# A change to a kernel

A Trainium2 kernel in Tile. Each change is traced through the code before it is run; then its result is given, and at the end why.

## The inputs

From the reference program:

~~~python
kernel_name = 'mk_conv_preact_d2_conv_nchw512_769f76'
~~~

The reference program's inputs, by name, type and shape:

~~~text
x: float32 [2, 512, 64, 64]
L0_conv_dw_w: float32 [512, 1, 3, 3]
L0_conv_dw_b: float32 [512]
L0_conv_ln_g: float32 [512]
L0_conv_ln_b: float32 [512]
L0_conv_off_w: float32 [512, 288]
L0_conv_off_b: float32 [288]
L0_conv_mask_w: float32 [512, 144]
L0_conv_mask_b: float32 [144]
L0_conv_in_w: float32 [512, 512]
L0_conv_in_b: float32 [512]
L0_conv_out_w: float32 [512, 512]
L0_conv_out_b: float32 [512]
L1_conv_Wq: float32 [64, 512]
L1_conv_Wk: float32 [64, 512]
L1_conv_Wv: float32 [512, 512]
L1_conv_align_w: float32 [64]
L1_conv_Wfc: float32 [512, 512]
L1_conv_bfc: float32 [512]
L1_conv_gamma: float32 [512]
L1_conv_beta: float32 [512]
~~~

## The kernel

This version passes the check below. Parts that the changes do not touch are left out, as marked.

~~~python
from collections import deque
from contextlib import ExitStack
import concourse.bass as bass
import concourse.tile as tile
from concourse import mybir
from concourse.masks import make_identity
from concourse._compat import with_exitstack
F32 = mybir.dt.float32
I32 = mybir.dt.int32
AF = mybir.ActivationFunctionType
ALU = mybir.AluOpType
AX = mybir.AxisListType
PSUM = bass.MemoryType.PSUM
DRAM = bass.MemoryType.DRAM
P = 128
NB = 2
C = 512
KB = C // P
H = W = 64
S = H * W
WP = W + 2
NPOS = WP * WP
XPL = 4420
G = 16
CG = C // G
NP = 9
GP = G * NP
CH = 512
NCH = S // CH
ROWS = CH // W
NT = S // P
NQ = NPOS // P
QLAST = NQ * P
CORNERS = (0, 1, WP, WP + 1)
DQ = 64
RND = 12582912.0
EPS = 1e-5
@with_exitstack
def general_path(ctx: ExitStack, tc: tile.TileContext, t_in: dict, out: bass.AP):
# ... lines 40 to 42 left out
    const = ctx.enter_context(tc.tile_pool(name="const", bufs=1))
    dram = ctx.enter_context(tc.tile_pool(name="dram", bufs=1, space=DRAM))
    tables = [dram.tile([NPOS * G, 4 * CG], F32, name=f"table{n}") for n in range(NB)]
    x1_d = [dram.tile([NCH, P, KB, CH], F32, name=f"x1_{n}") for n in range(NB)]
    c0_d = dram.tile([NCH, P, KB, CH], F32, name="c0")
    def load(name, shape, src=None, pool=const):
        t = pool.tile(shape, F32, name=f"{name}_sb")
        nc.sync.dma_start(t, t_in[name] if src is None else src)
        return t
    def load_w(name, cols, pool):
        return load(name, [P, KB, cols], t_in[name].rearrange("(kb p) m -> p kb m", p=P), pool)
    gmat = load("gmat", [P, P])
    ident = const.tile([P, P], F32, name="ident")
    make_identity(nc, ident)
    eps = const.tile([P, 1], F32, name="eps")
    nc.vector.memset(eps, EPS)
    stats2 = [const.tile([P, KB, NCH, 6], F32, name=f"stats2_{n}") for n in range(NB)]
    def group_norm(mv, k, small, psum):
        p1 = psum.tile([P, CH], F32, tag="st", name="gn_p1")
        nc.tensor.matmul(p1[:, : 2 * k], gmat, mv.rearrange("p k s -> p (k s)"), start=True, stop=True)
        gm = small.tile([P, k, 2], F32, name=f"gn_gm{k}")
        nc.vector.tensor_copy(gm.rearrange("p k s -> p (k s)"), p1[:, : 2 * k])
        d = small.tile([P, k], F32, name=f"gn_d{k}")
        nc.vector.tensor_sub(d, mv[:, :, 0], gm[:, :, 0])
        nc.vector.tensor_mul(d, d, d)
        p2 = psum.tile([P, CH], F32, tag="st", name="gn_p2")
        nc.tensor.matmul(p2[:, :k], gmat, d, start=True, stop=True)
        var = small.tile([P, k], F32, name=f"gn_var{k}")
        nc.vector.tensor_add(var, gm[:, :, 1], p2[:, :k])
        nc.scalar.activation(var, var, AF.Sqrt, bias=eps)
        sc = small.tile([P, k], F32, name=f"gn_sc{k}")
        nc.vector.reciprocal(sc, var)
        bi = small.tile([P, k], F32, name=f"gn_bi{k}")
        nc.vector.scalar_tensor_tensor(bi, gm[:, :, 0], -1.0, sc, ALU.mult, ALU.mult)
        return sc, bi
    with ExitStack() as l0:
        wp = l0.enter_context(tc.tile_pool(name="l0w", bufs=1))
        big = l0.enter_context(tc.tile_pool(name="l0big", bufs=4))
        cv = l0.enter_context(tc.tile_pool(name="l0conv", bufs=2))
        gp = l0.enter_context(tc.tile_pool(name="l0gather", bufs=4))
        sm = l0.enter_context(tc.tile_pool(name="l0small", bufs=2))
        ps = l0.enter_context(tc.tile_pool(name="l0ps", bufs=2, space=PSUM))
        xp = wp.tile([P, KB, XPL], F32, name="xp")
        for kb in range(KB):
# ... lines 87 to 104 left out
        ones = wp.tile([P, P], F32, name="ones_c")
        nc.vector.memset(ones, 1.0 / C)
        def build_table(n):
            for kb in range(KB):
                raw = []
                st = sm.tile([P, 8, 6], F32, name="gn_st")
                for h in range(2):
                    t = big.tile([P, S // 2], F32, tag="big", name="xraw")
# ... lines 113 to 116 left out
                mv = sm.tile([P, 1, 2], F32, name="gn_mv")
# ... lines 118 to 128 left out
            if QLAST < NPOS:
                z = sm.tile([(NPOS - QLAST) * G, 4 * CG], F32, name="zeros")
                nc.vector.memset(z, 0.0)
                nc.sync.dma_start(rows[QLAST * G :, :], z)
            for k in range(NQ):
                quad = big.tile([P, G, 4, CG], F32, tag="big", name="quad")
                for j, d in enumerate(CORNERS):
                    pq = ps.tile([P, C], F32, tag="mm", bufs=4, name="pq")
# ... lines 137 to 151 left out
        feats = {}
        def features(n, ch):
            a = cv.tile([P, KB, CH], F32, tag="conv", name="conv")
            for kb in range(KB):
                acc = a[:, kb, :].rearrange("p (r c) -> p r c", c=W)
                img = xp[:, kb, :NPOS].rearrange("p (r c) -> p r c", c=WP)
                for tap in range(9):
                    r0 = ch * ROWS + tap // 3
                    src = img[:, r0 : r0 + ROWS, tap % 3 : tap % 3 + W]
                    wt = dw_w[:, kb, tap : tap + 1]
                    if tap == 0:
                        nc.vector.tensor_scalar(acc, src, wt, dw_b[:, kb : kb + 1], ALU.mult, ALU.add)
                    else:
                        nc.vector.scalar_tensor_tensor(acc, src, wt, acc, ALU.mult, ALU.add)
                yield
            def mean_over_c(src):
                p = ps.tile([P, CH], F32, tag="st", name="p_mean")
                for kb in range(KB):
                    nc.tensor.matmul(p, ones, src[:, kb, :], start=(kb == 0), stop=(kb == KB - 1))
                return p
            mu = mean_over_c(a)
            nc.vector.tensor_sub(a, a, mu.unsqueeze(1).to_broadcast([P, KB, CH]))
            f = cv.tile([P, KB, CH], F32, tag="feat", name="feat")
            nc.scalar.activation(f, a, AF.Square)
            yield
            var = mean_over_c(f)
            rstd = sm.tile([P, CH], F32, name="rstd", bufs=1)
            nc.scalar.activation(rstd, var, AF.Sqrt, bias=eps)
            nc.vector.reciprocal(rstd, rstd)
            yield
            nc.vector.tensor_mul(a, a, rstd.unsqueeze(1).to_broadcast([P, KB, CH]))
            for kb in range(KB):
                nc.scalar.activation(
                    f[:, kb, :], a[:, kb, :], AF.Gelu,
                    bias=ln_b[:, kb : kb + 1], scale=ln_g[:, kb : kb + 1],
                )
            feats[n, ch] = f
            yield
        points = {}
        def sampling(n, t):
            f = feats[n, t // 4]
            cols = slice((t % 4) * P, (t % 4 + 1) * P)
            po = ps.tile([P, C], F32, tag="mm", bufs=4, name="po")
# ... lines 195 to 198 left out
            xy = sm.tile([P, 2 * GP], F32, name="xy")
# ... lines 200 to 203 left out
            m = sm.tile([P, G, NP], F32, name="m")
# ... lines 205 to 207 left out
            r = sm.tile([P, 2 * GP], F32, name="r")
# ... lines 209 to 211 left out
            pos = sm.tile([P, GP], F32, name="pos", bufs=1)
            nc.vector.scalar_tensor_tensor(pos, r[:, GP:], float(WP), r[:, :GP], ALU.mult, ALU.add)
            idx = sm.tile([P, GP], I32, name="idx")
            nc.vector.scalar_tensor_tensor(idx, pos, float(G), gidx, ALU.mult, ALU.add)
            yield
            sx = sm.tile([P, G], F32, name="sx")
# ... lines 218 to 224 left out
            wt = sm.tile([P, GP, 4], F32, name="wt")
            lo = sm.tile([P, GP], F32, name="lo", bufs=1)
            hi = sm.tile([P, GP], F32, name="hi", bufs=1)
# ... lines 228 to 236 left out
        def step(queue):
            while queue:
                try:
                    next(queue[0])
                    return
                except StopIteration:
                    queue.popleft()
        def drain(queue):
            while queue:
                step(queue)
# ... lines 247 to 250 left out
        for n in range(NB):
            for t in range(NT):
                ch, sub = divmod(t, 4)
                if sub == 0:
                    res = big.tile([P, KB, CH], F32, tag="big", name="res")
                    nc.sync.dma_start(res, x_v[n, :, :, ch * CH : (ch + 1) * CH])
                    dT = big.tile([P, KB, CH], F32, tag="big", name="dT")
# ... lines 258 to 265 left out
                acc = sm.tile([P, G, CG], F32, name="acc")
                for g in range(G):
                    v = gp.tile([P, NP, 4 * CG], F32, name="v")
# ... lines 269 to 282 left out
                pt = ps.tile([P, KB, P], F32, tag="tr", name="p_tr")
# ... lines 284 to 286 left out
                if sub == 3:
                    for cb in range(KB):
                        py = ps.tile([P, C], F32, tag="mm", bufs=4, name="py")
# ... lines 290 to 304 left out
    with ExitStack() as l1:
        xc = l1.enter_context(tc.tile_pool(name="xc", bufs=10))
        bnp = l1.enter_context(tc.tile_pool(name="bnp", bufs=1))
        gamma = load("L1_conv_gamma", [P, KB], None, bnp)
        beta = load("L1_conv_beta", [P, KB], None, bnp)
        bst = bnp.tile([P, KB, NB * NCH, 6], F32, name="bst")
        last = []
        with ExitStack() as at:
            aw = at.enter_context(tc.tile_pool(name="l1w", bufs=1))
            kv = at.enter_context(tc.tile_pool(name="l1kv", bufs=1))
            wk2 = at.enter_context(tc.tile_pool(name="l1work", bufs=2))
            ps = at.enter_context(tc.tile_pool(name="l1ps", bufs=2, space=PSUM))
# ... lines 317 to 321 left out
            ones = aw.tile([P, P], F32, name="ones_k")
            nc.vector.memset(ones, 1.0)
            nmz = aw.tile([P, 4, DQ + 1], F32, name="nmz")
            nc.vector.memset(nmz, 0.0)
            wv = xc.tile([P, KB, C], F32, tag="xc", name="wv")
            nc.sync.dma_start(wv, t_in["L1_conv_Wv"].rearrange("(kb p) m -> p kb m", p=P))
            wc = aw.tile([P, KB, C], F32, name="wc")
            for cb in range(KB):
                pw = ps.tile([P, C], F32, tag="mm", name="pw")
# ... lines 331 to 336 left out
            for n in range(NB):
                mv = wk2.tile([P, KB, 2], F32, name="mv2")
# ... lines 339 to 341 left out
                kT = kv.tile([DQ + 1, S], F32, name="kT")
                nc.vector.memset(kT[DQ : DQ + 1, :], 1.0)
                vt = kv.tile([P, S // P, C], F32, name="vt")
                xs = []
                for ch in range(NCH):
                    xt = xc.tile([P, KB, CH], F32, tag="xc", name="xt")
# ... lines 348 to 354 left out
                    pk = ps.tile([P, CH], F32, tag="mm", name="pk")
# ... lines 356 to 360 left out
                    for sub in range(4):
                        pv = ps.tile([P, C], F32, tag="av", bufs=4, name="pv")
# ... lines 363 to 368 left out
                def queries(qb):
                    pq = ps.tile([P, CH], F32, tag="mm", name="pq")
# ... lines 371 to 374 left out
                    q = wk2.tile([DQ + 1, CH], F32, name="q")
                    nc.scalar.activation(q[:DQ, :], pq[:DQ, :], AF.Tanh)
                    nc.vector.tensor_scalar(q[:DQ, :], q[:DQ, :], al, None, ALU.mult)
                    mx = wk2.tile([P, 4, NCH], F32, name="mx")
                    for qi in range(4):
                        for j in range(NCH):
                            pm = ps.tile([P, CH], F32, tag="mm", name="pm")
# ... lines 382 to 387 left out
                    pn = ps.tile([P, CH], F32, tag="mm", name="pn")
# ... lines 389 to 393 left out
                for qb in range(NCH):
                    qn = queries(qb + 1) if qb + 1 < NCH else None
                    av = [ps.tile([P, CH], F32, tag="av", bufs=4, name=f"av{cb}") for cb in range(KB)]
                    tot = wk2.tile([P, CH], F32, name="tot", bufs=1)
                    def probs(kt):
                        pS = ps.tile([P, CH], F32, tag="st", name="pS")
                        nc.tensor.matmul(pS, kT[:, kt * P : (kt + 1) * P], q, start=True, stop=True)
                        e = wk2.tile([P, CH], F32, name="e", bufs=3)
                        nc.scalar.activation(e, pS, AF.Exp)
                        if kt == 0:
                            nc.vector.tensor_copy(tot, e)
                        else:
                            nc.vector.tensor_add(tot, tot, e)
                        return e
# ... lines 408 to 416 left out
                    pr = ps.tile([P, CH], F32, tag="mm", name="pr")
                    nc.tensor.matmul(pr, ones, tot, start=True, stop=True)
                    rin = wk2.tile([P, CH], F32, name="rin", bufs=1)
                    nc.vector.reciprocal(rin, pr)
                    ct = xc.tile([P, KB, CH], F32, tag="xc", name="ct")
                    for cb in range(KB):
                        nc.vector.tensor_mul(ct[:, cb, :], av[cb], rin)
                        pf = ps.tile([P, CH], F32, tag="mm", name="pf")
# ... lines 425 to 438 left out
        fin = l1.enter_context(tc.tile_pool(name="fin", bufs=4))
        bmv = bnp.tile([P, KB, 2], F32, name="bmv")
        for kb in range(KB):
            nc.vector.bn_aggr(bmv[:, kb, :], bst[:, kb, :, :].rearrange("p a b -> p (a b)"))
        bsc = bnp.tile([P, KB], F32, name="bsc")
# ... lines 444 to 446 left out
        bsh = bnp.tile([P, KB], F32, name="bsh")
        nc.vector.tensor_mul(bsh, bmv[:, :, 0], bsc)
        nc.vector.tensor_sub(bsh, beta, bsh)
        for n in reversed(range(NB)):
            for ch in range(NCH):
                xr = fin.tile([P, KB, CH], F32, name="xr")
                nc.sync.dma_start(xr, x1_d[n][ch])
                if n + 1 < NB:
                    ct = fin.tile([P, KB, CH], F32, name="cr")
# ... lines 456 to 465 left out
WIN = W + 4
PR, PC = 4, 8
SY, SX = PR + 4, PC + 4
SN = SY * SX
PX = W // PC
SEL0 = (PR - 1) * SX + PC - 1
NW = 25
NSEQ = NB * NCH
SUM_MAX = 1e20
SCORE_MAX = 40.0
@with_exitstack
def kernel_body(ctx: ExitStack, tc: tile.TileContext, t_in: dict, out: bass.AP):
    nc = tc.nc
    keep = ctx.enter_context(tc.tile_pool(name="keep", bufs=1))
    far = keep.tile([P, NSEQ], F32, name="far")
    sums = keep.tile([P, 2, 4 * G], F32, name="sums")
    nc.vector.memset(sums, 1.0)
    window_path(tc, t_in, out, far, sums)
    with tc.tile_pool(name="flag", bufs=1) as fp, tc.tile_pool(name="flagps", bufs=1, space=PSUM) as fps:
        ident = fp.tile([P, P], F32, name="ident_f")
        make_identity(nc, ident)
        om1 = fp.tile([P, 1], F32, name="om1")
        nc.vector.tensor_reduce(om1, far, AX.X, ALU.max)
        nc.vector.tensor_scalar(om1, om1, 0.0, 2.0, ALU.is_gt, ALU.mult)
        sm1 = fp.tile([P, 1], F32, name="sm1")
# ... lines 491 to 496 left out
        pt = fps.tile([1, P], F32, name="pt_f")
        nc.tensor.transpose(pt, om1, ident)
        om2 = fp.tile([1, 1], F32, name="om2")
        nc.vector.tensor_reduce(om2, pt, AX.X, ALU.max)
        al = fp.tile([DQ, 2], F32, name="al_f")
# ... lines 502 to 504 left out
        pa = fps.tile([1, 1], F32, name="pa_f")
        nc.tensor.matmul(pa, al[:, 1:2], al[:, 0:1], start=True, stop=True)
        nc.vector.tensor_max(om2, om2, pa)
        beyond = keep.tile([1, 1], I32, name="beyond")
# ... lines 509 to 514 left out
def window_path(ctx: ExitStack, tc: tile.TileContext, t_in: dict, out: bass.AP, far: bass.AP, sums: bass.AP):
# ... lines 516 to 518 left out
    const = ctx.enter_context(tc.tile_pool(name="wconst", bufs=1))
    dram = ctx.enter_context(tc.tile_pool(name="wdram", bufs=1, space=DRAM))
    x1_d = [dram.tile([NCH, P, KB, CH], F32, name=f"wx1_{n}") for n in range(NB)]
    c0_d = dram.tile([NCH, P, KB, CH], F32, name="wc0")
    def load(name, shape, src=None, pool=const):
        t = pool.tile(shape, F32, name=f"{name}_sb")
        nc.sync.dma_start(t, t_in[name] if src is None else src)
        return t
    def load_w(name, cols, pool):
        return load(name, [P, KB, cols], t_in[name].rearrange("(kb p) m -> p kb m", p=P), pool)
    gmat = load("gmat", [P, P])
    ident = const.tile([P, P], F32, name="ident")
    make_identity(nc, ident)
    eps = const.tile([P, 1], F32, name="eps")
    nc.vector.memset(eps, EPS)
    stats2 = [const.tile([P, KB, NCH, 6], F32, name=f"stats2_{n}") for n in range(NB)]
    def group_norm_steps(mv, k, small, psum, result):
        p1 = psum.tile([P, CH], F32, tag="mm", name="gn_p1")
        nc.tensor.matmul(p1[:, : 2 * k], gmat, mv.rearrange("p k s -> p (k s)"), start=True, stop=True)
        yield
        gm = small.tile([P, k, 2], F32, name=f"gn_gm{k}")
        nc.vector.tensor_copy(gm.rearrange("p k s -> p (k s)"), p1[:, : 2 * k])
        d = small.tile([P, k], F32, name=f"gn_d{k}")
# ... lines 542 to 544 left out
        p2 = psum.tile([P, CH], F32, tag="mm", name="gn_p2")
        nc.tensor.matmul(p2[:, :k], gmat, d, start=True, stop=True)
        yield
        var = small.tile([P, k], F32, name=f"gn_var{k}")
# ... lines 549 to 551 left out
        sc = small.tile([P, k], F32, name=f"gn_sc{k}")
        nc.vector.reciprocal(sc, var)
        bi = small.tile([P, k], F32, name=f"gn_bi{k}")
        nc.vector.scalar_tensor_tensor(bi, gm[:, :, 0], -1.0, sc, ALU.mult, ALU.mult)
        result += [sc, bi]
    def group_norm(mv, k, small, psum):
        result = []
        for _ in group_norm_steps(mv, k, small, psum, result):
            pass
        return result
    with ExitStack() as l0:
        wp = l0.enter_context(tc.tile_pool(name="w0w", bufs=1))
        io = l0.enter_context(tc.tile_pool(name="w0io", bufs=1))
        cv = l0.enter_context(tc.tile_pool(name="w0conv", bufs=1))
        sm = l0.enter_context(tc.tile_pool(name="w0small", bufs=1))
        ps = l0.enter_context(tc.tile_pool(name="w0ps", bufs=4, space=PSUM))
        xt_d = [dram.tile([WIN, WIN, C], F32, name=f"xt_{n}") for n in range(NB)]
        aw_d = [dram.tile([4 * P, CH], F32, name=f"aw_{i}") for i in range(2)]
        xn = wp.tile([P, KB, ROWS + 2, W], F32, name="xn")
        bt = wp.tile([P, G, 2 * PX, PR * PC], F32, name="bt")
        awT = [wp.tile([P, G, CH // 2], F32, name=f"awT{h}") for h in range(2)]
        img = [t.rearrange("p g q -> p (g q)") for t in awT]
        img += [bt.rearrange("p g q d -> p (g q d)")[:, h * S : (h + 1) * S] for h in range(2)]
        for kb in range(KB):
            for h in range(2):
                eng = nc.sync if h else nc.scalar
                eng.dma_start(img[kb][:, h * (S // 2) : (h + 1) * (S // 2)], x_v[0, :, kb, h * (S // 2) : (h + 1) * (S // 2)])
        in_w = load_w("L0_conv_in_w", C, wp)
        in_b = load("L0_conv_in_b", [P, C], t_in["L0_conv_in_b"].partition_broadcast(P), wp)
# ... lines 581 to 584 left out
        om_w = wp.tile([P, KB, 3, NP, G], F32, name="om_w_pg")
        om_b = wp.tile([P, 3, NP, G], F32, name="om_b_pg")
        om_w0 = cv.tile([P, KB, 3 * GP], F32, tag="feat", name="om_w_sb")
        nc.sync.dma_start(om_w0, t_in["om_w"].rearrange("(kb p) m -> p kb m", p=P))
        om_b0 = cv.tile([P, 3 * GP], F32, tag="dT", name="om_b_sb")
        nc.sync.dma_start(om_b0, t_in["om_b"].partition_broadcast(P))
        for kb in range(KB):
            nc.gpsimd.tensor_copy(om_w[:, kb], om_w0[:, kb].rearrange("p (a g k) -> p a k g", a=3, k=NP))
        nc.gpsimd.tensor_copy(om_b, om_b0.rearrange("p (a g k) -> p a k g", a=3, k=NP))
        out_w = load_w("L0_conv_out_w", C, wp)
        out_b = load("L0_conv_out_b", [P, KB], None, wp)
        ones = wp.tile([P, P], F32, name="ones_c")
        nc.vector.memset(ones, 1.0 / C)
        id32 = wp.tile([P, 32], F32, name="id32")
# ... lines 599 to 601 left out
        sel = wp.tile([P, SEL0 + SN], F32, name="sel")
# ... lines 603 to 607 left out
        zero = cv.tile([P, C], F32, tag="conv", name="zero")
# ... lines 609 to 614 left out
        def image_stats(n):
            mv = sm.tile([P, KB, 2], F32, name="gn_mv")
            size = CH if n == 0 else CH // 2
            pieces, ahead = deque((kb, h) for kb in range(KB) for h in range(S // size)), deque()
            for kb in range(KB):
                st = sm.tile([P, 16, 6], F32, name="gn_st")
                for h in range(S // size):
                    if n == 0:
                        t = img[kb][:, h * size : (h + 1) * size]
                    else:
                        while len(ahead) < 2 and pieces:
                            k2, h2 = pieces.popleft()
                            ahead.append(io.tile([P, size], F32, name="xraw", bufs=2))
                            nc.sync.dma_start(ahead[-1], x_v[n, :, k2, h2 * size : (h2 + 1) * size])
                        t = ahead.popleft()
                    nc.vector.bn_stats(st[:, h, :], t)
                    yield
                nc.vector.bn_aggr(mv[:, kb, :], st[:, : S // size].rearrange("p a b -> p (a b)"))
            yield
            result = []
            yield from group_norm_steps(mv, KB, sm, ps, result)
            sc, bi = result
            gn[n] = [sm.tile([P, KB], F32, name=f"gn_{k}{n}") for k in ("scale", "bias")]
            nc.vector.tensor_copy(gn[n][0], sc)
            nc.vector.tensor_copy(gn[n][1], bi)
        def project(i):
            n, ch = divmod(i, NCH)
            sc, bi = gn[n]
            lo, hi = max(ch * ROWS - 1, 0), min(ch * ROWS + ROWS + 1, H)
            r0 = lo - (ch * ROWS - 1)
            raws = deque()
            def read(kb):
                if i == 0:
                    raws.append(img[kb][:, lo * W : hi * W].rearrange("p (r c) -> p r c", c=W))
                else:
                    t = io.tile([P, ROWS + 2, W], F32, name="raw", bufs=2)
                    nc.sync.dma_start(t[:, : hi - lo, :].rearrange("p r c -> p (r c)"), x_v[n, :, kb, lo * W : hi * W])
                    raws.append(t[:, : hi - lo, :])
            read(0)
            read(1)
            yield
            if ch == 0:
                nc.gpsimd.memset(xn[:, :, 0, :], 0.0)
            if ch == NCH - 1:
                nc.gpsimd.memset(xn[:, :, ROWS + 1, :], 0.0)
            for kb in range(KB):
                nc.scalar.activation(
                    xn[:, kb, r0 : r0 + hi - lo, :], raws.popleft(),
                    AF.Identity, bias=bi[:, kb : kb + 1], scale=sc[:, kb : kb + 1],
                )
                if kb + 2 < KB:
                    read(kb + 2)
                yield
            for t in range(ROWS // 2):
                pq = ps.tile([P, C], F32, tag="mm", name="pq")
                for kb in range(KB):
                    nc.tensor.matmul(
                        pq, xn[:, kb, 1 + 2 * t : 3 + 2 * t, :].rearrange("p r c -> p (r c)"), in_w[:, kb, :],
                        start=(kb == 0), stop=(kb == KB - 1),
                    )
                yield
                xj = io.tile([P, C], F32, name="xj", bufs=2)
                nc.vector.tensor_add(xj, pq, in_b)
                for r in range(2):
                    nc.sync.dma_start(xt_d[n][2 + ch * ROWS + 2 * t + r, 2 : W + 2, :], xj[r * W : (r + 1) * W, :])
                yield
        feats = {}
        def features(i):
            a = cv.tile([P, KB, CH], F32, tag="conv", name="conv")
            def tap_of(kb, tap):
                dy, dx = tap // 3, tap % 3 - 1
                acc = a[:, kb, :].rearrange("p (r c) -> p r c", c=W)
                src = xn[:, kb, dy : dy + ROWS, max(dx, 0) : W + min(dx, 0)]
                return acc[:, :, max(-dx, 0) : W + min(-dx, 0)], src, dw_w[:, kb, tap : tap + 1]
            for kb in range(KB):
                dst, src, wt = tap_of(kb, 1)
                nc.scalar.activation(dst, src, AF.Identity, bias=dw_b[:, kb : kb + 1], scale=wt)
            yield
            for kb in range(KB):
                for tap in (0, 2, 3, 4, 5, 6, 7, 8):
                    dst, src, wt = tap_of(kb, tap)
                    nc.vector.scalar_tensor_tensor(dst, src, wt, dst, ALU.mult, ALU.add)
                    if tap < 8:
                        yield
                if kb == 1:
                    tot = sm.tile([P, CH], F32, tag="tot", name="tot")
                    nc.gpsimd.tensor_add(tot, a[:, 0, :], a[:, 1, :])
                elif kb > 1:
                    nc.gpsimd.tensor_add(tot, tot, a[:, kb, :])
                yield
            def mean_over_c(tot):
                p = ps.tile([P, CH], F32, tag="mm", name="p_mean")
                nc.tensor.matmul(p, ones, tot, start=True, stop=True)
                return p
            mu = mean_over_c(tot)
            yield
            nc.vector.tensor_sub(a, a, mu.unsqueeze(1).to_broadcast([P, KB, CH]))
            f = cv.tile([P, KB, CH], F32, tag="feat", name="feat")
            for kb in range(KB):
                nc.scalar.activation(f[:, kb, :], a[:, kb, :], AF.Square)
                if kb == 1:
                    sq = sm.tile([P, CH], F32, tag="tot", name="sq")
                    nc.gpsimd.tensor_add(sq, f[:, 0, :], f[:, 1, :])
                elif kb > 1:
                    nc.gpsimd.tensor_add(sq, sq, f[:, kb, :])
            yield
            var = mean_over_c(sq)
            rstd = sm.tile([P, CH], F32, tag="tot", name="rstd")
            nc.scalar.activation(rstd, var, AF.Sqrt, bias=eps)
            yield
            nc.vector.reciprocal(rstd, rstd)
            nc.vector.tensor_mul(a, a, rstd.unsqueeze(1).to_broadcast([P, KB, CH]))
            yield
            for kb in range(KB):
                nc.scalar.activation(
                    f[:, kb, :].rearrange("p (c q) -> p c q", c=PC), a[:, kb, :].rearrange("p (q c) -> p c q", c=PC),
                    AF.Gelu, bias=ln_b[:, kb : kb + 1], scale=ln_g[:, kb : kb + 1],
                )
            feats[i] = f
            yield
        def weights(i):
            f = feats.pop(i)
            o = sm.tile([P, 3, NP, 4 * G], F32, tag="o", name="o")
            for t in range(4):
                po = ps.tile([P, CH], F32, tag="mm", name="po")
# ... lines 740 to 753 left out
            tx = sm.tile([P, 2, 3, NP, 4 * G], F32, tag="tx", name="tx")
# ... lines 755 to 763 left out
            sx = sm.tile([P, 4 * G], F32, name="sx")
# ... lines 765 to 767 left out
            nc.vector.reciprocal(sx, sx)
            nc.vector.tensor_mul(m, m, sx.unsqueeze(1).to_broadcast([P, NP, 4 * G]))
            yield
            nc.vector.tensor_mul(tx[:, 1], tx[:, 1], m.unsqueeze(1).to_broadcast([P, 3, NP, 4 * G]))
            aw = sm.tile([P, 5, 5, 4 * G], F32, name="aw")
            nc.gpsimd.memset(aw.rearrange("p y x q -> p (y x q)"), 0.0)
            yield
            myk = tx[:, 1].rearrange("p d k q -> p k d q")
            txk = tx[:, 0].rearrange("p d k q -> p k d q")
            for k in (4, 0, 1, 2, 3, 5, 6, 7, 8):
                kx, ky = divmod(k, 3)
                dst = aw[:, ky : ky + 3, kx : kx + 3, :]
                pk = dst if k == 4 else sm.tile([P, 3, 3, 4 * G], F32, tag="pk", name="pk")
# ... lines 781 to 784 left out
                if k != 4:
                    nc.vector.tensor_add(dst, dst, pk)
                yield
            at = sm.tile([P, 4, NW * G], F32, tag="o", name="at")
            nc.scalar.copy(
                at.rearrange("p t (w g) -> p t w g", g=G), aw.rearrange("p y x (t g) -> p t (y x) g", t=4)
            )
            yield
            r = sm.tile([P, 4, CH], F32, tag="tx", name="rows")
            for b in range(4):
                nr = min(P, NW * G - P * b)
                pt = ps.tile([P, 4, P], F32, tag="mm", name="p_tr")
                for t in range(4):
                    nc.tensor.transpose(pt[:nr, t, :], at[:, t, P * b : P * b + nr], ident)
                nc.scalar.copy(r[:nr, b, :], pt[:nr].rearrange("p t q -> p (t q)"))
                nc.sync.dma_start(aw_d[i % 2][P * b : P * b + nr, :], r[:nr, b, :])
                yield
            for half in range(2):
                for q0 in (64 * (i % 2), 64 * (i % 2) + 32):
                    nc.sync.dma_start(
                        awT[half][q0 : q0 + NW],
                        aw_d[i % 2][: NW * G, half * (CH // 2) : (half + 1) * (CH // 2)].rearrange("(w g) q -> w g q", g=G),
                    )
            yield
        patches = {}
        def fetch(i, s):
            if i >= NSEQ:
                return
            n, ch = divmod(i, NCH)
            t = io.tile([P, PX, C], F32, name="patch", bufs=2)
            for p in range(PX):
                nc.sync.dma_start(
                    t[:SN, p, :], xt_d[n][ch * ROWS + PR * s : ch * ROWS + PR * s + SY, PC * p : PC * p + SX, :]
                )
            patches[i, s] = t
        def sample(i):
            n, ch = divmod(i, NCH)
            q0 = 64 * (i % 2)
            at = [
                [t[q : q + NW].rearrange("w g (c s r p) -> w c r g s p", c=PC // 2, s=2, r=PR) for q in (q0, q0 + 32)]
                for t in awT
            ]
            for half, r in [(half, r) for half in range(2) for r in range(PR)]:
                pb = ps.tile([P, 4, 2 * PX * G], F32, tag="big", bufs=2, name="pb")
                for k in (0, 2, 1, 3):
                    off, h = SEL0 - (r * SX + half * 4 + k), k // 2
                    nc.tensor.matmul(
                        pb[:SN, k, :], sel[q0 + 32 * h : q0 + 32 * h + NW, off : off + SN], at[half][h][:, k, r],
                        start=True, stop=True,
                    )
                d0 = r * PC + half * 4
                dst = bt[:SN].rearrange("s g q d -> s d (g q)")[:, d0 : d0 + 4, :]
                nc.scalar.copy(dst, pb[:SN])
                yield
            res = {}
            def read(cb):
                res[cb] = io.tile([P, CH], F32, name="res", bufs=2)
                nc.sync.dma_start(res[cb], x_v[n, :, cb, ch * CH : (ch + 1) * CH])
            dT = cv.tile([P, KB, CH], F32, tag="dT", name="dT")
            for s in range(2):
                xp = patches.pop((i, s))
                for cb in range(KB):
                    pa = ps.tile([P, PX, 4, PR * PC], F32, tag="big", bufs=2, name="pa")
                    for p in range(PX):
                        nc.tensor.matmul(
                            pa[:, p], xp[:SN, p, cb * P : (cb + 1) * P],
                            bt[:SN, 4 * cb : 4 * cb + 4, PX * s + p, :], start=True, stop=True,
                        )
                    for q in range(4):
                        rows = slice(CG * q, CG * (q + 1))
                        dst = dT[rows, cb, s * (CH // 2) : (s + 1) * (CH // 2)].rearrange(
                            "p (r q c) -> p q r c", r=PR, c=PC)
                        src = pa[rows, :, q, :].rearrange("p q (r c) -> p q r c", c=PC)
                        nc.scalar.copy(dst, src)
                    if s and cb < 2:
                        read(cb)
                    if cb == KB - 1:
                        fetch(i + 1, s)
                    yield
            for cb in range(KB):
                py = ps.tile([P, CH], F32, tag="mm", name="py")
                for kb in range(KB):
                    nc.tensor.matmul(
                        py, out_w[:, kb, cb * P : (cb + 1) * P], dT[:, kb, :], start=(kb == 0), stop=(kb == KB - 1)
                    )
                yield
                t = res.pop(cb)
                nc.vector.scalar_tensor_tensor(t, py, out_b[:, cb : cb + 1], t, ALU.add, ALU.add)
                nc.vector.bn_stats(stats2[n][:, cb, ch, :], t)
                nc.sync.dma_start(x1_d[n][ch][:, cb, :], t)
                if cb + 2 < KB:
                    read(cb + 2)
                yield
        def run(*generators):
            for gen in generators:
                for _ in gen:
                    pass
        class Chain:
            def __init__(self, stage, i):
                self.steps = stage(i) if 0 <= i < NSEQ else iter(())
            def __call__(self, steps=1):
                for _ in range(steps):
                    next(self.steps, None)
            def rest(self):
                for _ in self.steps:
                    pass
        def period(y, v, m, w, f, g, p, more):
            p()
            f(3)
            y()
            y()
            v(4)
            more()
            v()
            for taps in (4, 4):
                y()
                f(taps)
                more()
                y()
            for k, taps in enumerate((5, 5, 5, 4)):
                more()
                w()
                f(taps)
                if k:
                    m(2)
                w()
                more()
            m(2)
            f(2)
            f()
            w()
            y()
            f()
            y()
            w()
            m()
            p()
            w()
            m()
            p()
            w(2)
            m()
            p()
            w()
            m()
            p()
            f()
            w()
            m()
            f()
            more()
            for k, steps in enumerate((2, 2, 2, 1)):
                p()
                w(steps)
                if k == 0:
                    f()
                p()
                more()
                if k < 3:
                    m()
            g()
            w()
# ... lines 947 to 962 left out
    with ExitStack() as l1:
        xc = l1.enter_context(tc.tile_pool(name="w1xc", bufs=10))
        bnp = l1.enter_context(tc.tile_pool(name="w1bnp", bufs=1))
        gamma = load("L1_conv_gamma", [P, KB], None, bnp)
        beta = load("L1_conv_beta", [P, KB], None, bnp)
        bst = bnp.tile([P, KB, NB * NCH, 6], F32, name="bst")
        last = []
        with ExitStack() as at:
            aw = at.enter_context(tc.tile_pool(name="w1w", bufs=1))
            kv = at.enter_context(tc.tile_pool(name="w1kv", bufs=1))
            wk2 = at.enter_context(tc.tile_pool(name="w1work", bufs=2))
            ps = at.enter_context(tc.tile_pool(name="w1ps", bufs=2, space=PSUM))
            wq = aw.tile([P, KB, 2, DQ], F32, name="wq2")
            wk = aw.tile([P, KB, 2, DQ], F32, name="wk2")
            al = aw.tile([P, 1], F32, name="al2")
# ... lines 978 to 983 left out
            ones = aw.tile([P, P], F32, name="ones_k")
            nc.vector.memset(ones, 1.0)
            wv = xc.tile([P, KB, C], F32, tag="xc", name="wv")
            nc.sync.dma_start(wv, t_in["L1_conv_Wv"].rearrange("(kb p) m -> p kb m", p=P))
            wc = aw.tile([P, KB, C], F32, name="wc")
            for cb in range(KB):
                pw = ps.tile([P, C], F32, tag="mm", name="pw")
# ... lines 991 to 996 left out
            NPAIR = S // P // 2
            for n in range(NB):
                mv = wk2.tile([P, KB, 2], F32, name="mv2")
# ... lines 1000 to 1002 left out
                kT = kv.tile([P, S], F32, name="kT")
                vt = kv.tile([P, S // P, C], F32, name="vt")
                xs = []
                for ch in range(NCH):
                    xt = xc.tile([P, KB, CH], F32, tag="xc", name="xt")
# ... lines 1008 to 1014 left out
                    pk = ps.tile([P, CH], F32, tag="mm", name="pk")
# ... lines 1016 to 1021 left out
                    for sub in range(4):
                        pv = ps.tile([P, C], F32, tag="av", bufs=4, name="pv")
# ... lines 1024 to 1029 left out
                def queries(qb):
                    pq = ps.tile([P, CH], F32, tag="mm", name="pq")
                    for kb in range(KB):
                        nc.tensor.matmul(
                            pq, wq[:, kb].rearrange("p h d -> p (h d)"), xs[qb][:, kb, :],
                            start=(kb == 0), stop=(kb == KB - 1),
                        )
                    q = wk2.tile([P, CH], F32, name="q")
                    nc.scalar.activation(q, pq, AF.Tanh)
                    nc.vector.tensor_scalar(q, q, al, None, ALU.mult)
                    return q
                tots = {}
                def probs(qb, kp, q):
                    pS = ps.tile([P, 2, CH], F32, tag="st", bufs=1, name="pS")
# ... lines 1044 to 1046 left out
                    e = wk2.tile([P, 2, CH], F32, name="e", bufs=3)
                    nc.scalar.activation(e, pS, AF.Exp)
                    if kp == 0:
                        tots[qb] = wk2.tile([P, CH], F32, name="tot", bufs=2)
# ... lines 1051 to 1057 left out
                for qb in range(NCH):
                    av = [ps.tile([P, CH], F32, tag="av", bufs=4, name=f"av{cb}") for cb in range(KB)]
# ... lines 1060 to 1076 left out
                    pr = ps.tile([P, CH], F32, tag="mm", name="pr")
                    nc.tensor.matmul(pr, ones, tot, start=True, stop=True)
                    rin = wk2.tile([P, CH], F32, name="rin", bufs=1)
                    nc.vector.reciprocal(rin, pr)
                    ct = xc.tile([P, KB, CH], F32, tag="xc", name="ct")
                    for cb in range(KB):
                        nc.vector.tensor_mul(ct[:, cb, :], av[cb], rin)
                    for cb in range(KB):
                        pf = ps.tile([P, CH], F32, tag="mm", name="pf")
# ... lines 1086 to 1099 left out
        fin = l1.enter_context(tc.tile_pool(name="w1fin", bufs=4))
        bmv = bnp.tile([P, KB, 2], F32, name="bmv")
        for kb in range(KB):
            nc.vector.bn_aggr(bmv[:, kb, :], bst[:, kb, :, :].rearrange("p a b -> p (a b)"))
        bsc = bnp.tile([P, KB], F32, name="bsc")
# ... lines 1105 to 1107 left out
        bsh = bnp.tile([P, KB], F32, name="bsh")
        nc.vector.tensor_mul(bsh, bmv[:, :, 0], bsc)
        nc.vector.tensor_sub(bsh, beta, bsh)
        for n in reversed(range(NB)):
            for ch in range(NCH):
                xr = fin.tile([P, KB, CH], F32, name="xr")
                nc.sync.dma_start(xr, x1_d[n][ch])
                if n + 1 < NB:
                    ct = fin.tile([P, KB, CH], F32, name="cr")
# ... lines 1117 to 1140 left out
    pix, pt = np.arange(P)[:, None], np.arange(GP)[None, :]
# ... lines 1142 to 1144 left out
    row, col = pos // WP, pos % WP
# ... lines 1146 to 1150 left out
def kernel(**inputs):
# ... lines 1152 to 1155 left out
    for name, a in _arrays(inputs).items():
        arrays[f"in_{name}"] = a
        aps[name] = nc.dram_tensor(f"in_{name}", a.shape, mybir.dt.from_np(a.dtype), kind="ExternalInput").ap()
    out = nc.dram_tensor("out_0", (NB, C, H, W), F32, kind="ExternalOutput").ap()
# ... lines 1160 to 1164 left out
~~~

## The check

Each version is built for the chip and then run in the instruction-level simulator with its race detector on. The run must end, and the outputs must be finite and agree with the reference within bounds. A version can fail by a data race, a semaphore race, a deadlock, NaN or inf, wrong values, a read of memory that it has not written, or a refusal by the build. The simulator fills memory that was never written with NaN and refuses most reads of bytes that still belong to an earlier tile. Tile gives a tile its slot at its first write; tiles of one tag take their slots in the order in which the code first writes them, while other ready work may be reordered; a deadlock over slots is found when the kernel is built.

## Change 1, to the kernel above

~~~diff
--- before.py
+++ after.py
@@ -566,12 +566,13 @@
         sm = l0.enter_context(tc.tile_pool(name="w0small", bufs=1))
         ps = l0.enter_context(tc.tile_pool(name="w0ps", bufs=4, space=PSUM))
         xt_d = [dram.tile([WIN, WIN, C], F32, name=f"xt_{n}") for n in range(NB)]
-        aw_d = [dram.tile([4 * P, CH], F32, name=f"aw_{i}") for i in range(2)]
         xn = wp.tile([P, KB, ROWS + 2, W], F32, name="xn")
         bt = wp.tile([P, G, 2 * PX, PR * PC], F32, name="bt")
-        awT = [wp.tile([P, G, CH // 2], F32, name=f"awT{h}") for h in range(2)]
-        img = [t.rearrange("p g q -> p (g q)") for t in awT]
-        img += [bt.rearrange("p g q d -> p (g q d)")[:, h * S : (h + 1) * S] for h in range(2)]
+        awT = wp.tile([P, G, P], F32, name="awT")
+        img = [bt.rearrange("p g q d -> p (g q d)")[:, h * S : (h + 1) * S] for h in range(2)]
+        img += [
+            io.tile([P, PX, C], F32, tag="patch", name=f"img{h}", bufs=2).rearrange("p q c -> p (q c)") for h in range(2)
+        ]
         for kb in range(KB):
             for h in range(2):
                 eng = nc.sync if h else nc.scalar
@@ -586,7 +587,7 @@
         om_b = wp.tile([P, 3, NP, G], F32, name="om_b_pg")
         om_w0 = cv.tile([P, KB, 3 * GP], F32, tag="feat", name="om_w_sb")
         nc.sync.dma_start(om_w0, t_in["om_w"].rearrange("(kb p) m -> p kb m", p=P))
-        om_b0 = cv.tile([P, 3 * GP], F32, tag="dT", name="om_b_sb")
+        om_b0 = cv.tile([P, 3 * GP], F32, tag="dT", name="om_b_sb", bufs=2)
         nc.sync.dma_start(om_b0, t_in["om_b"].partition_broadcast(P))
         for kb in range(KB):
             nc.gpsimd.tensor_copy(om_w[:, kb], om_w0[:, kb].rearrange("p (a g k) -> p a k g", a=3, k=NP))
@@ -647,11 +648,11 @@
                 if i == 0:
                     raws.append(img[kb][:, lo * W : hi * W].rearrange("p (r c) -> p r c", c=W))
                 else:
-                    t = io.tile([P, ROWS + 2, W], F32, name="raw", bufs=2)
+                    t = io.tile([P, ROWS + 2, W], F32, name="raw", bufs=3)
                     nc.sync.dma_start(t[:, : hi - lo, :].rearrange("p r c -> p (r c)"), x_v[n, :, kb, lo * W : hi * W])
                     raws.append(t[:, : hi - lo, :])
-            read(0)
-            read(1)
+            for kb in range(3):
+                read(kb)
             yield
             if ch == 0:
                 nc.gpsimd.memset(xn[:, :, 0, :], 0.0)
@@ -662,8 +663,8 @@
                     xn[:, kb, r0 : r0 + hi - lo, :], raws.popleft(),
                     AF.Identity, bias=bi[:, kb : kb + 1], scale=sc[:, kb : kb + 1],
                 )
-                if kb + 2 < KB:
-                    read(kb + 2)
+                if kb + 3 < KB:
+                    read(kb + 3)
                 yield
             for t in range(ROWS // 2):
                 pq = ps.tile([P, C], F32, tag="mm", name="pq")
@@ -730,11 +731,14 @@
                     f[:, kb, :].rearrange("p (c q) -> p c q", c=PC), a[:, kb, :].rearrange("p (q c) -> p c q", c=PC),
                     AF.Gelu, bias=ln_b[:, kb : kb + 1], scale=ln_g[:, kb : kb + 1],
                 )
-            feats[i] = f
-            yield
+                if kb % 2:
+                    feats[i] = f
+                    yield
         def weights(i):
             f = feats.pop(i)
-            o = sm.tile([P, 3, NP, 4 * G], F32, tag="o", name="o")
+            o = sm.tile([P, 3, NP, 4 * G], F32, name="o")
+            aw = sm.tile([P, 5, 5, 4 * G], F32, name="aw")
+            nc.gpsimd.memset(aw.rearrange("p y x q -> p (y x q)"), 0.0)
             for t in range(4):
                 po = ps.tile([P, CH], F32, tag="mm", name="po")
                 for kb in range(KB):
@@ -768,11 +772,10 @@
             nc.vector.reciprocal(sx, sx)
             nc.vector.tensor_mul(m, m, sx.unsqueeze(1).to_broadcast([P, NP, 4 * G]))
             yield
-            nc.vector.tensor_mul(tx[:, 1], tx[:, 1], m.unsqueeze(1).to_broadcast([P, 3, NP, 4 * G]))
-            aw = sm.tile([P, 5, 5, 4 * G], F32, name="aw")
-            nc.gpsimd.memset(aw.rearrange("p y x q -> p (y x q)"), 0.0)
-            yield
-            myk = tx[:, 1].rearrange("p d k q -> p k d q")
+            my = sm.tile([P, 3, NP, 4 * G], F32, name="my")
+            nc.vector.tensor_mul(my, tx[:, 1], m.unsqueeze(1).to_broadcast([P, 3, NP, 4 * G]))
+            yield
+            myk = my.rearrange("p d k q -> p k d q")
             txk = tx[:, 0].rearrange("p d k q -> p k d q")
             for k in (4, 0, 1, 2, 3, 5, 6, 7, 8):
                 kx, ky = divmod(k, 3)
@@ -785,27 +788,17 @@
                 if k != 4:
                     nc.vector.tensor_add(dst, dst, pk)
                 yield
-            at = sm.tile([P, 4, NW * G], F32, tag="o", name="at")
+            at = sm.tile([P, G, 4, 32], F32, tag="tx", name="at")
             nc.scalar.copy(
-                at.rearrange("p t (w g) -> p t w g", g=G), aw.rearrange("p y x (t g) -> p t (y x) g", t=4)
+                at.rearrange("p g t w -> p w t g")[:, :NW], aw.rearrange("p y x (t g) -> p (y x) t g", t=4)
             )
             yield
-            r = sm.tile([P, 4, CH], F32, tag="tx", name="rows")
             for b in range(4):
-                nr = min(P, NW * G - P * b)
                 pt = ps.tile([P, 4, P], F32, tag="mm", name="p_tr")
-                for t in range(4):
-                    nc.tensor.transpose(pt[:nr, t, :], at[:, t, P * b : P * b + nr], ident)
-                nc.scalar.copy(r[:nr, b, :], pt[:nr].rearrange("p t q -> p (t q)"))
-                nc.sync.dma_start(aw_d[i % 2][P * b : P * b + nr, :], r[:nr, b, :])
-                yield
-            for half in range(2):
-                for q0 in (64 * (i % 2), 64 * (i % 2) + 32):
-                    nc.sync.dma_start(
-                        awT[half][q0 : q0 + NW],
-                        aw_d[i % 2][: NW * G, half * (CH // 2) : (half + 1) * (CH // 2)].rearrange("(w g) q -> w g q", g=G),
-                    )
-            yield
+                for g in range(4):
+                    nc.tensor.transpose(pt[:, g, :], at[:, 4 * b + g].rearrange("p t w -> p (t w)"), ident)
+                nc.scalar.copy(awT[:, 4 * b : 4 * b + 4, :], pt)
+                yield
         patches = {}
         def fetch(i, s):
             if i >= NSEQ:
@@ -819,28 +812,22 @@
             patches[i, s] = t
         def sample(i):
             n, ch = divmod(i, NCH)
-            q0 = 64 * (i % 2)
-            at = [
-                [t[q : q + NW].rearrange("w g (c s r p) -> w c r g s p", c=PC // 2, s=2, r=PR) for q in (q0, q0 + 32)]
-                for t in awT
-            ]
-            for half, r in [(half, r) for half in range(2) for r in range(PR)]:
+            at = [awT[32 * t : 32 * t + NW].rearrange("w g (c s r p) -> w c r g s p", c=2, s=2, r=PR) for t in range(4)]
+            for d0 in range(0, PR * PC, 4):
                 pb = ps.tile([P, 4, 2 * PX * G], F32, tag="big", bufs=2, name="pb")
                 for k in (0, 2, 1, 3):
-                    off, h = SEL0 - (r * SX + half * 4 + k), k // 2
+                    r, c = divmod(d0 + k, PC)
+                    off, t = SEL0 - (r * SX + c), c // 2
                     nc.tensor.matmul(
-                        pb[:SN, k, :], sel[q0 + 32 * h : q0 + 32 * h + NW, off : off + SN], at[half][h][:, k, r],
-                        start=True, stop=True,
+                        pb[:SN, k, :], sel[32 * t : 32 * t + NW, off : off + SN], at[t][:, c % 2, r], start=True, stop=True
                     )
-                d0 = r * PC + half * 4
-                dst = bt[:SN].rearrange("s g q d -> s d (g q)")[:, d0 : d0 + 4, :]
-                nc.scalar.copy(dst, pb[:SN])
+                nc.scalar.copy(bt[:SN].rearrange("s g q d -> s d (g q)")[:, d0 : d0 + 4, :], pb[:SN])
                 yield
             res = {}
             def read(cb):
-                res[cb] = io.tile([P, CH], F32, name="res", bufs=2)
+                res[cb] = io.tile([P, CH], F32, name="res", bufs=4)
                 nc.sync.dma_start(res[cb], x_v[n, :, cb, ch * CH : (ch + 1) * CH])
-            dT = cv.tile([P, KB, CH], F32, tag="dT", name="dT")
+            dT = cv.tile([P, KB, CH], F32, tag="dT", name="dT", bufs=2)
             for s in range(2):
                 xp = patches.pop((i, s))
                 for cb in range(KB):
@@ -856,7 +843,7 @@
                             "p (r q c) -> p q r c", r=PR, c=PC)
                         src = pa[rows, :, q, :].rearrange("p q (r c) -> p q r c", c=PC)
                         nc.scalar.copy(dst, src)
-                    if s and cb < 2:
+                    if s:
                         read(cb)
                     if cb == KB - 1:
                         fetch(i + 1, s)
@@ -872,8 +859,6 @@
                 nc.vector.scalar_tensor_tensor(t, py, out_b[:, cb : cb + 1], t, ALU.add, ALU.add)
                 nc.vector.bn_stats(stats2[n][:, cb, ch, :], t)
                 nc.sync.dma_start(x1_d[n][ch][:, cb, :], t)
-                if cb + 2 < KB:
-                    read(cb + 2)
                 yield
         def run(*generators):
             for gen in generators:
@@ -890,51 +875,46 @@
                     pass
         def period(y, v, m, w, f, g, p, more):
             p()
+            y()
+            v(4)
             f(3)
             y()
-            y()
-            v(4)
-            more()
-            v()
-            for taps in (4, 4):
-                y()
-                f(taps)
-                more()
-                y()
-            for k, taps in enumerate((5, 5, 5, 4)):
-                more()
-                w()
-                f(taps)
-                if k:
-                    m(2)
+            for taps in (6, 7, 7, 6):
+                m(2)
                 w()
                 more()
-            m(2)
-            f(2)
+                f(taps)
+                w()
+                more()
+            f(3)
+            w()
+            m()
+            w()
+            m()
             f()
-            w()
             y()
             f()
             y()
-            w()
             m()
             p()
-            w()
-            m()
-            p()
+            y()
             w(2)
-            m()
-            p()
-            w()
+            y()
             m()
             p()
             f()
             w()
+            y()
+            w()
+            p()
             m()
             f()
+            y()
+            p()
             more()
-            for k, steps in enumerate((2, 2, 2, 1)):
+            for k, steps in enumerate((1, 2, 2, 3)):
                 p()
+                more()
                 w(steps)
                 if k == 0:
                     f()
@@ -942,7 +922,10 @@
                 more()
                 if k < 3:
                     m()
-            g()
+                if k == 0:
+                    f()
+                if k == 2:
+                    g()
             w()
         run(image_stats(0), project(0), features(0), project(1))
         v = Chain(weights, 0)
~~~

### Trace

1. Hunks in order.
- a: `aw_d` goes. `awT` becomes one `[P, G, P]` tile. `img[0..1]` lie in `bt`; `img[2..3]` are new tiles of tag `patch`, bufs 2.
- b: `om_b0`, tag `dT`, bufs 2.
- c, d: `raw` bufs 3, three reads ahead.
- e: `features` publishes `feats[i]` and yields at kb 1 and 3. `o` loses its explicit tag; the `aw` tile and memset move to the top of `weights`.
- f: new tile `my` replaces the in-place product on `tx[:, 1]`.
- g: `at` becomes `[P, G, 4, 32]`, tag `tx`. The copy writes `[:, :NW]`. Transposes go into `pt[:, g, :]`, then a copy into `awT`. The DRAM round trip goes.
- h: `sample` reads `awT` at partitions 32t, `sel` at 32t. `res` bufs 4, `dT` bufs 2.
- i, j: `read(cb)` for every cb at s = 1; the later prefetch goes.
- k, l: new order of steps in `period`.

2. Hunk a, slots. Each `img` tile holds `PX * C` = 8 × 512 = 4096 = S floats per partition, so the shape fits an image plane. Both `patch` slots are taken by the opening DMAs and are released after `image_stats(0)` and `project(0)` read them. Both of those run in `run(image_stats(0), project(0), features(0), project(1))`, and neither needs a `fetch` patch. No cycle forms here. `bt` holds 16 × 16 × 32 = 8192 = 2S floats, which covers `img[0]` and `img[1]`.

3. Space, per partition, change only.
- `awT`: 2 × 16 KiB becomes 16 × 128 × 4 = 8 KiB, −24 KiB.
- `dT`: second slot of 4 × 512 × 4, +8 KiB.
- `raw`: 10 × 64 × 4 = 2560 B, +2.5 KiB.
- `res`: two more slots of 2 KiB, +4 KiB.
- `my`: 3 × 9 × 64 × 4 = 6912 B, +6.75 KiB.
- Tag `o`: 6912 B as before (old `at` was 6400 B).
- Tag `tx`: max(13824, 8192) B, unchanged.
The net is about −2.75 KiB, so SBUF shrinks. PSUM tiles keep their sizes: `pt` is one bank, `pb` 4 × 256 × 4 = 4 KiB.

4. Hunks c, d. Reads 0, 1, 2 fill three slots. At kb = 0 the activation consumes raw 0 and `read(3)` takes its slot; kb = 1..3 read nothing more. Four reads meet four `popleft` calls, and every slot is freed by an activation that precedes the next claim.

5. Hunk g, who writes `at` before it is read? The tile is `at = sm.tile([P, G, 4, 32], F32, tag="tx", name="at")`, 2048 floats per partition. Its only writer is `nc.scalar.copy(at.rearrange("p g t w -> p w t g")[:, :NW], ...)`. After the rearrange, dim 1 is w, so `[:, :NW]` writes w = 0..24 for every t and g: 25 × 4 × 16 = 1600 floats. The source `aw` as `p (y x) t g` is also [P, 25, 4, 16], so the shapes agree. Columns w = 25..31, 448 floats, get no write under the name `at`.

6. The reader is `nc.tensor.transpose(pt[:, g, :], at[:, 4 * b + g].rearrange("p t w -> p (t w)"), ident)`. For b = 0, g = 0 the operand is `at[:, 0]` flattened to 128 columns, index 32t + w. It includes columns 25..31, 57..63, 89..95 and 121..127, none of which the copy wrote. There is no slice on w. The last trip, b = 3, g = 3, reads `at[:, 15]` the same way.

7. What do those bytes hold? Pool `w0small` has bufs 1, so tag `tx` has one slot of 13824 B. The tile `tx` of the same `weights(i)` held it just before: 2 × 3 × 9 × 64 = 3456 floats, covering all of the 2048 that `at` spans. The `my` product reads `tx[:, 1]` whole and `txk` reads `tx[:, 0]`, so in the passing code these were written. `at` gets the slot at the copy, after `tx` is released. The gap columns therefore still belong to `tx`, and the simulator refuses such a read. Is there a memset that closes it? The added `nc.gpsimd.memset` targets `aw`, not `at`. The allocation, copy and transposes are printed in full in the diff with nothing between them. The old code transposed `at[:, t, P * b : P * b + nr]` of a `[P, 4, NW * G]` tile that the copy filled entirely. That `sample` later reads only `awT[32 * t : 32 * t + NW]` does not help, because the refusal is at the transpose's read. This is met in `weights(0)`, at the first transpose.

8. Could the build stop earlier over hunk h? For d0 = 0, k order 0, 2, 1, 3 gives c = 0, 2, 1, 3 and t = 0, 1, 0, 1. For d0 = 4, c = 4, 6, 5, 7 and t = 2, 3, 2, 3. Both operands start at partition 32t, up to 96, with 25 rows. The Trainium skill, "TensorE: Matmul & The Clock Gate", allows tile positions at 0, 32, 64 and 96 matching the operands' start partitions, so these are legal. Banks: each k slice is 256 floats, 1 KiB; k 0, 1 lie in the first bank and k 2, 3 in the second. t = c // 2 is equal for k 0, 1 and for k 2, 3, so each bank of one `pb` sees a single row tile, which meets the warning on row tiles in the Trainium skill, "PSUM — Partial Sum Buffer". The moving operand is g, s, p = 16 × 2 × 8 = 256 columns, and `c s r p` = 2 × 2 × 4 × 8 = 128 matches `awT`'s last dim. The lines filling `sel` are left out; the old code read it at the same four start partitions.

9. Hunk g operands. The transpose output `pt[:, g, :]` is fp32, 128 × 128, in PSUM; ScalarE copies PSUM to SBUF. The copy into `at` has three free dims on each side. These are legal engines and memories.

10. Hunks i, j. At s = 1, cb 0..3 each claim a `res` slot, four of four, popped in the `py` loop. The next sample's reads claim slots only if the previous output loop precedes them; the binding of `y` and `m` to chains is in lines left out. `dT` with two slots allows one sample of overlap.

11. Hunks e, f, k, l. `feats[i]` is set after kb = 1, with kb 2 and 3 of the Gelu still to be traced; a `weights` step traced between the two yields would read squares. In `period`, `g()` comes at k = 2, after the last `f()` at k = 0, which fits the added yield, but the chain binding and the yields of `weights` are left out. `awT` is now single, so `weights(i+1)` must write it after `sample(i)` has traced its eight `pb` trips. `aw` has one slot and its memset now comes first, needing the previous `at` copy finished before it. These orders cannot be settled from the printed lines; a slot deadlock at build or wrong values remain possible, not shown.

12. Weighing. Space falls, operands are legal, banks are respected. A build-time slot deadlock from the new `period` would come first but is not shown by any printed line. The read of `at` columns w = 25..31, still holding `tx` bytes, occurs on every schedule at the first transpose of `weights(0)`. The forecast is a refused read of another tile's data.

Verdict before the run: it reads memory that it has not written, or goes out of bounds (chance of passing: 5 in 100).

### Result

The version passed the check.

## Why change 1 passed

A near version failed with a data race:

~~~text
PsumBankConflict: PSUM bank conflict (core 0): PE WRITE(pb_614) and the earlier PE WRITE(pb_614) both use PSUM bank 4, partitions 0-31, and nothing orders them: the earlier instruction is PE instruction #87 and engine PE is only synchronized with PE instructions through #86. PSUM collision: two Tensor Engine matmuls from different row tiles (stationary operands at SBUF partitions 0 and 32, tiling mode 32x128) write the same PSUM bank quadrant (partitions 0-95 and 0-95) without ordering. The PE array runs different row tiles of one tiling mode concurrently; on trn2 this is NRT error 1004 (PSUM_COLLISION) at 4 or more fp32 columns per matmul and silently wrong sums at 1-2 columns.
[cut]
~~~

From that version to this one:

~~~diff
--- before.py
+++ after.py
@@ -814,12 +814,13 @@
             n, ch = divmod(i, NCH)
             at = [awT[32 * t : 32 * t + NW].rearrange("w g (c s r p) -> w c r g s p", c=2, s=2, r=PR) for t in range(4)]
-            for c, r in [(c, r) for c in range(2) for r in range(PR)]:
+            for d0 in range(0, PR * PC, 4):
                 pb = ps.tile([P, 4, 2 * PX * G], F32, tag="big", bufs=2, name="pb")
-                for t in (0, 2, 1, 3):
-                    off = SEL0 - (r * SX + 2 * t + c)
+                for k in (0, 2, 1, 3):
+                    r, c = divmod(d0 + k, PC)
+                    off, t = SEL0 - (r * SX + c), c // 2
                     nc.tensor.matmul(
-                        pb[:SN, t, :], sel[32 * t : 32 * t + NW, off : off + SN], at[t][:, c, r], start=True, stop=True
+                        pb[:SN, k, :], sel[32 * t : 32 * t + NW, off : off + SN], at[t][:, c % 2, r], start=True, stop=True
                     )
-                nc.scalar.copy(bt[:SN].rearrange("s g q (r t c) -> s r c t (g q)", r=PR, c=2)[:, r, c], pb[:SN])
+                nc.scalar.copy(bt[:SN].rearrange("s g q d -> s d (g q)")[:, d0 : d0 + 4, :], pb[:SN])
                 yield
             res = {}
~~~

The weak place is the `pb` loop of `sample`. A slice `pb[:SN, k, :]` is 256 floats, 1 KiB, so slices 0, 1 share one 2 KiB bank and 2, 3 the next.

The deciding rule comes from the Trainium skill, "PSUM — Partial Sum Buffer", and the message agrees: different row tiles may not write one bank at once without ordering.

`off, t = SEL0 - (r * SX + c), c // 2` keeps it. `d0` is a multiple of 4, so k 0, 1 share one t and k 2, 3 another: t = 0, 1 for d0 = 0, t = 2, 3 for d0 = 4.

The near version wrote `pb[:SN, t, :]` from `sel[32 * t : ...]`, so t = 0 and t = 1 shared a bank. That matches "SBUF partitions 0 and 32", a single shared bank and partitions 0-95 (SN = 96). #87 is likely the t = 0 matmul.

The passing version does read columns w = 25..31 of `at`, which its copy never writes. The transpose sends column 32t + w to partition 32t + w only, and `sample` contracts over `awT[32 * t : 32 * t + NW]`, so those rows reach no output. Behaviour on a chip is not run.

The trace in hindsight. Step 7 went wrong: "The gap columns therefore still belong to `tx`, and the simulator refuses such a read." The count of steps 5 and 6 is right (7 × 4 × 16 = 448 floats unwritten under `at`, read by the transpose). The step assumed that the refusal covers a transpose reading the gaps of a tile written by a strided copy. The run ended without one; why is not printed.

The step set aside the consumer's slice ("does not help"). Following the data would have shown that the gaps land in partitions 25..31 of each quadrant, which `awT[32 * t : 32 * t + NW]` excludes, so only the refusal carried the forecast. Step 12's "occurs on every schedule" is true of the read, not of a failure. Step 8 closed the bank risk correctly, and step 3's −2.75 KiB recounts.

To carry over. When matmuls from different 32-partition row tiles write slices of one PSUM tile, map each slice to its 2 KiB bank and check that each bank sees one row tile. When a transpose reads padding columns of a reused slot, follow them to their output partitions and see whether a consumer reads them, which decides whether outputs are affected; this run shows that a refusal of the read itself is not certain.
